# A change to a kernel

A Trainium2 kernel in raw Bass for eight cores. Each change is traced through the code before it is run; then its result is given, and at the end why.

## The inputs

From the reference program:

~~~python
kernel_name = 'mk_recurrent_d2_jaxref_r8_6f845b'
~~~

The reference program's inputs, by name, type and shape, before any split over the cores:

~~~text
L0_attn_x: float32 [4, 512, 256]
L0_attn_Wq: float32 [256, 256]
L0_attn_Wk: float32 [256, 256]
L0_attn_Wv: float32 [256, 256]
L0_attn_Wo: float32 [256, 256]
L0_attn_bo: float32 [256]
L0_ffn_gate_W_packed: int32 [2048, 128]
L0_ffn_gate_scales: float32 [2048, 8]
L0_ffn_up_W_packed: int32 [2048, 128]
L0_ffn_up_scales: float32 [2048, 8]
L0_ffn_down_W_packed: int32 [256, 1024]
L0_ffn_down_scales: float32 [256, 64]
L1_attn_w_q: float32 [256, 2048]
L1_attn_b_q: float32 [2048]
L1_attn_w_k: float32 [256, 2048]
L1_attn_b_k: float32 [2048]
L1_attn_w_v: float32 [256, 2048]
L1_attn_b_v: float32 [2048]
L1_attn_w_o: float32 [2048, 256]
L1_attn_b_o: float32 [256]
L1_ffn_gate_w: float32 [16, 256]
L1_ffn_expert_bias: float32 [16]
L1_ffn_w1: float32 [16, 256, 176]
L1_ffn_w2: float32 [16, 176, 256]
L1_ffn_w3: float32 [16, 256, 176]
L1_ffn_sw1: float32 [256, 352]
L1_ffn_sw2: float32 [352, 256]
L1_ffn_sw3: float32 [256, 352]
~~~

## The kernel

This version passes the check below. Parts that the changes do not touch are left out, as marked.

~~~python
from contextlib import ExitStack
import concourse.bass as bass
import numpy as np
from concourse import mybir
F32 = mybir.dt.float32
F16 = mybir.dt.float16
BF16 = mybir.dt.bfloat16
I32 = mybir.dt.int32
U16 = mybir.dt.uint16
U8 = mybir.dt.uint8
FP8 = mybir.dt.float8e3
ALU = mybir.AluOpType
ACT = mybir.ActivationFunctionType
AX = mybir.AxisListType
P = 128
B, T, D = 4, 512, 256
CORES = 8
SHARERS = CORES // B
NT = T // P
OWN = T // SHARERS
NO = OWN // P
DC = D // P
H0, HD0 = 16, 16
# ... lines 24 to 35 left out
STACK = 3 * HD0
ROWS = STACK + 2
SHIFT = 64.0
SHIFT_PAIR = float(np.full(2, SHIFT, np.float16).view(np.float32)[0])
VCOL, VLO, VPAD = 2 * HD0 + 1, HD0 + 1, 2 * HD0 + 2
KEYPLACE = {0: (0, 0, 0), 1: (1, 0, T), 3: (1, 3 * P, T + 3 * P), 2: (2, 0, 2 * T)}
PTW = 2 * T + 2 * P
ROWPLACE = {3: (0, 0), 2: (1, 0), 0: (1, 3 * P), 1: (2, 0)}
# ... lines 44 to 46 left out
    first = t // SHARERS * SHARERS * P + t % SHARERS
# ... lines 48 to 50 left out
        self.sem, self.n = sem, 0
# ... lines 52 to 56 left out
def split_product(pe, out, lhs, rhs, start, stop):
    mm = None
    n = len(lhs)
    for c in range(n):
        for i, (a, b) in enumerate(((0, 0), (0, 1), (1, 0))):
            mm = pe.matmul(out, lhs[c][a], rhs[c][b], start=start and c == 0 and i == 0,
                           stop=stop and c == n - 1 and i == 2, skip_group_check=True)
    return mm
# ... lines 65 to 68 left out
class LayerNorm:
    def __init__(self, nc, ctx, tag, x, xT, ident, eps_tile, banks, interleaved, xn, parts):
        sb = lambda n, s, d: ctx.enter_context(nc.sbuf_tensor(f"{n}_{tag}", s, d))
        sem = lambda n: ctx.enter_context(nc.semaphore(f"{n}_{tag}"))
        self.x, self.ident, self.banks, self.interleaved, self.xn, self.parts = x, ident, banks, interleaved, xn, parts
# ... lines 74 to 149 left out
        sb = lambda name, shape, dt, c=ctx: c.enter_context(nc.sbuf_tensor("s_" + name, shape, dt))
        stored = ctx.enter_context(nc.semaphore("output_stored"))
        x = sb("x", [P, NT, D], F32)
        xT = sb("xT", [P, 2, DC, T], F16)
        ident, ident_b = sb("ident", [P, P], F16), sb("ident_b", [P, P], BF16)
        zeros = sb("zeros", [P, P], F16)
        eps_tile = sb("eps", [P, 1], F32)
        mine = sb("mine", [P, SHARERS], F32)
        bqkv = [sb(f"b{n}1", [P, H1], F32) for n in "qkv"]
        psum = [ctx.enter_context(nc.psum_tensor(f"bank{i}", [P, 512], F32)) for i in range(8)]
# ... lines 160 to 171 left out
STAGE = 1024
HALF0 = MLP // 2
CODE_SCALE = 2.0 ** 14
GROUPS, SPREAD = 8, P // 8
LOADS = 2
class Fp4Buffers:
    def __init__(self, nc, ctx):
        sb = lambda n, s, d: ctx.enter_context(nc.sbuf_tensor("fp4_" + n, s, d))
        self.codes = [sb(f"codes{m}", [P, MLP], I32) for m in range(3)]
        self.scales = [[sb(f"scale_{n}{m}", [P, MLP], dt) for m in range(3)] for n, dt in (("hi", BF16), ("lo", F16))]
        self.packed = sb("packed", [P, 2, HALF0], U16)
        self.code, self.sign = sb("code", [P, 2, HALF0], U16), sb("sign", [P, 2, HALF0], U16)
        self.each = sb("each", [P, 3, P], F32)
        self.each_hi, self.each_lo = sb("each_hi", [P, 3, P], BF16), sb("each_lo", [P, 3, P], F16)
def layer0(nc, A, x, xT, mine, ident, ident_b, zeros, eps_tile, fp4, wqk1, wv1, bqkv, psum):
    SC = HD0 ** -0.5
    with ExitStack() as c:
        sb = lambda n, s, d, cc=c: cc.enter_context(nc.sbuf_tensor("b0_" + n, s, d))
        sem = lambda n: c.enter_context(nc.semaphore("b0_" + n))
# ... lines 191 to 193 left out
        wqkv = sb("wqkv", [P, 2, DC, 3 * D], F16)
# ... lines 195 to 199 left out
        qs, ks = sb("qs", [P, H0 // 2, T], F16), sb("ks", [P, H0 // 2, T], F16)
        vs = sb("vs", [P, NT, H0, VPAD], F16)
        nm = sb("nm", [P, 4, 2, 2, NT], F32)
        nmp = sb("nmp", [P, 4, 2, 2, 2, NT], F16)
        nmT = sb("nmT", [32, 4, P], F16)
        ex = sb("ex", [P, 2, PTW], F32)
        pT = sb("pT", [P, 2, 2, PTW], F16)
        g4 = sb("g4", [P, 4, T], F32)
        gsq, ga, gt, gb = (g4[:, i, :] for i in range(4))
# ... lines 209 to 220 stand in the diff
        early.close()
        o = sb("o", [P, NT, D], F32)
        orec, osum = sb("orec", [P, NT, 2], F32), sb("osum", [P, NT, 2, HD0], F32)
        oparts = sb("oparts", [P, 2, NT, P], F16)
        oT = sb("oT", [P, DC, 2, T], F16)
        flat = pT[:, :, :, :].rearrange("p a b w -> p (a b w)")
# ... lines 227 to 237 stand in the diff
        codes_loaded = [sem(f"codes_loaded{u}") for u in range(LOADS)]
        scales_loaded = [sem(f"scales_loaded{u}") for u in range(LOADS)]
# ... lines 240 to 247 stand in the diff
            sem(n) for n in ("st_mm", "exp_done", "p_hi", "p_lo", "av_mm", "o_read", "o_done"))
        o_lo, ot_mm, ot_done, wo_mm = (sem(n) for n in ("o_lo", "ot_mm", "ot_done", "wo_mm"))
        g_mm, u_mm, sq_r, ga_r, gt_r, gb_r, gp_r, h_hi, h_lo, d_mm = (
            sem(n) for n in ("g_mm", "u_mm", "sq", "ga", "gt", "gb", "gp", "h_hi", "h_lo", "d_mm"))
# ... lines 252 to 258 stand in the diff
        def piece_parts(i):
            w, m = pieces[i]
            cols = slice(0, STAGE)
            return (wqk1[:, m, 0, cols], wqk1[:, m, 1, cols]) if w == "wqk" else (wv1[:, 0, m, cols], wv1[:, 1, m, cols])
# ... lines 263 to 269 left out
        def w_target(u, nib):
            m, half = UNITS[u]
            cols = slice(half * HALF0, (half + 1) * HALF0)
            if m < 2:
                return wffn[m][:, 0, nib, cols], wffn[m][:, 1, nib, cols]
# ... lines 275 to 280 stand in the diff
        def hidden_lo(eng, s):
            eng.wait_ge(gp_r, s + 1)
            eng.wait_ge(h_hi, s + 1)
            eng.tensor_tensor(hT[:, s % 2, 1, :], gp[:, :], hT[:, s % 2, 0, :], ALU.subtract).then_inc(h_lo, 1)
# ... lines 285 to 288 left out
        def probs_hi(eng, h):
            eng.wait_ge(exp_done, 3 * h + 3)
            if h >= 2:
                eng.wait_ge(av_mm, h - 1)
            if h < P_HI_ON_ACT:
                ins = eng.activation(pT[:, h % 2, 0, :], ex[:, h % 2, :], ACT.Copy)
            else:
# ... lines 296 to 302 stand in the diff
        TURN_STEP = 14
        START_FILL = (14, 2, 7)
        NORM_FILL = 32
        with nc.Block() as block:
            @block.sync
            def _(sp):
# ... lines 309 to 311 left out
                def load_codes(u):
                    m, half = UNITS[u]
                    cols = slice(half * HALF0, (half + 1) * HALF0)
                    if u >= LOADS:
                        sp.wait_ge(codes_loaded[u % LOADS], 16 * (u // LOADS))
                    sp.dma_start(fp4.codes[m][:, cols], A[f"codes{m}"][:, cols]).then_inc(codes_loaded[u % LOADS], 16)
                def spread_scales(u):
                    m, half = UNITS[u]
                    cols = slice(half * HALF0, (half + 1) * HALF0)
                    if u >= LOADS:
                        sp.wait_ge(scales_loaded[u % LOADS], 32 * (u // LOADS))
# ... lines 323 to 346 stand in the diff
                        r = 64 * par + STACK
                        sp.dma_start(qs[r:r + 2, 2 * g:2 * g + 2, :].rearrange("a m (t q) -> a (m t) q", q=P),
                                     nmT[16 * par:16 * par + 16, g, :]).then_inc(nm_rows[g], 16)
# ... lines 350 to 372 stand in the diff
                maxima_in(1)
                maxima_in(2)
                sp.wait_ge(w_done, 4 * len(UNITS))
                sp.wait_ge(qkvo_lo, 4)
                for i, (w, m) in enumerate(pieces):
                    if i >= 2:
                        sp.wait_ge(a_lo[i % 2], i // 2)
                    sp.dma_start(stage[:, i % 2, :], A["wqk1" if w == "wqk" else "wv1"][
                        m * P:(m + 1) * P, 0:STAGE]).then_inc(a_loaded[i % 2], 16)
                    if i == 1:
                        maxima_in(3)
# ... lines 384 to 391 stand in the diff
                for m in (ident, ident_b, causal, causal_t, zeros):
                    pool.memset(m[:, :], 0.0).then_inc(made, 1)
                pool.wait_ge(made, 6)
                for m in (ident, ident_b):
                    pool.affine_select(out=m[:, :], in_=m[:, :], compare_op=ALU.not_equal, fill=1.0, base=0,
                                       pattern=[[-1, P]], channel_multiplier=1).then_inc(made, 1)
                for m, sign in ((causal[:, T - P:T], 1), (causal_t[:, :], -1)):
                    pool.affine_select(out=m, in_=m, compare_op=ALU.is_ge, fill=MASKED, base=0,
                                       pattern=[[-sign, P]], channel_multiplier=sign).then_inc(made, 1)
# ... lines 401 to 417 stand in the diff
                    h = s - 1
# ... lines 419 to 429 left out
            def _(pe):
                def fill(bank, n):
                    zeros4 = zeros[:, :].rearrange("p (a q) -> p a q", a=1).broadcast_to([P, NT, P])
                    for _ in range(n):
                        pe.matmul(bank[:, :].rearrange("p (a q) -> p a q", a=NT), zeros[:, :], zeros4, start=True, stop=True,
                                  skip_group_check=True)
# ... lines 436 to 448 stand in the diff
                            mm = pe.matmul(X[b][:, col:col + w], q[:, i * P:(i + 1) * P], k[:, 0:w], start=True,
                                           stop=True, skip_group_check=True)
                        mm.then_inc(m_mm, 1)
                def maxima_rows(g):
# ... lines 453 to 466 stand in the diff
                            col = KEYPLACE[kb][1]
                            w = T - kb * P
                            pe.matmul(X[b][:, col:col + w], ks[first:first + ROWS, row, kb * P:(kb + 1) * P],
                                      qs[first:first + ROWS, row, kb * P:T], start=n == 0, stop=False,
                                      skip_group_check=True)
                    for b in range(3):
                        for kb in BANKKEYS[b]:
                            col = KEYPLACE[kb][1]
                            mm = pe.matmul(X[b][:, col:col + P], ident_b[:, :], causal_t[:, :], start=False, stop=True,
                                           skip_group_check=True)
                        mm.then_inc(st_mm, 1)
                def weighted(h):
# ... lines 479 to 484 stand in the diff
                        pe.wait_ge(ot_done, 1)
                    for t in range(NT):
                        col = (t * 2 + h % 2) * VCOL
                        for kb in range(t + 1):
                            src = KEYPLACE[kb][2] + (t - kb) * P
                            for a, w in ((0, VCOL), (1, VLO)):
                                mm = pe.matmul(O[:, col:col + w], pT[:, h % 2, a, src:src + P], vs[:, kb, h, 0:w],
                                               start=kb == 0 and a == 0, stop=kb == t and a == 1, skip_group_check=True)
                    mm.then_inc(av_mm, 1)
                def hidden(m, s):
                    bank, done = ((GB, g_mm), (UB, u_mm))[m]
                    if s % 8 == 0:
# ... lines 497 to 502 stand in the diff
                def down(s, tiles):
                    if s % 8 == 0:
                        pe.wait_ge(w_done, 4 * ((s // 8) * 3 + 3))
                    pe.wait_ge(h_lo, s + 1)
                    for t in tiles:
                        mm = split_product(pe, FB[t // 2][:, (t % 2) * D:(t % 2 + 1) * D],
# ... lines 509 to 511 left out
                def output_turn(cc, pairs_read):
                    pe.wait_ge(o_lo, cc + 1)
                    pe.wait_ge(o_read, pairs_read)
                    for a in range(2):
                        for t in range(NT):
                            mm = pe.transpose(TURN[:, (a * NT + t) * P:(a * NT + t + 1) * P], oparts[:, a, t, :], ident[:, :])
                    mm.then_inc(ot_mm, 1)
                pe.wait_ge(made, 10)
                for j in range(2):
                    fill(FB[0], START_FILL[j])
                    ln.tensor(pe, j)
# ... lines 523 to 548 stand in the diff
                    late = h % 4 == 0 and f >= 0
                    if 0 <= h < H0 and not late:
# ... lines 551 to 553 left out
                    if s == H0 + 1:
# ... lines 555 to 562 stand in the diff
                        hidden(1, f)
# ... lines 564 to 600 left out
                    elif 0 <= f - 1 and s != TURN_STEP:
                        down(f - 1, range(NT))
            @block.scalar
# ... lines 604 to 610 stand in the diff
                def unit_pack(u):
                    m, half = UNITS[u]
                    act.wait_ge(codes_loaded[u % LOADS], 16 * (u // LOADS + 1))
                    if u >= 2:
                        act.wait_ge(code_ready, u - 1)
                    act.activation(fp4.packed[:, u % 2, :],
                                   fp4.codes[m][:, half * HALF0:(half + 1) * HALF0].bitcast(U8)[:, 0:4 * HALF0:4],
                                   ACT.Copy).then_inc(pack_done, 1)
# ... lines 619 to 625 left out
                act.activation(fp4.each[:, :, :], fp4.each[:, :, :], ACT.Copy, scale=CODE_SCALE).then_inc(each_split[0], 1)
                act.wait_ge(each_split[0], 1)
                act.activation(fp4.each_hi[:, :, :], fp4.each[:, :, :], ACT.Copy).then_inc(each_split[0], 1)
# ... lines 629 to 655 stand in the diff
                        if h >= 2:
                            act.wait_ge(p_lo, h - 1)
                        for b, (c0, c1) in enumerate(((0, T), (T, 2 * T), (2 * T, PTW))):
# ... lines 659 to 676 left out
                    for u in late_units(s - 1):
                        if u + 1 < len(UNITS):
                            unit_pack(u + 1)
                    for i in piece_steps(s):
# ... lines 681 to 686 stand in the diff
                            act.wait_ge(gb_r, f)
                        act.activation(gt, ga, ACT.Tanh, scale=GELU_K * GELU_C).then_inc(gt_r, 1)
# ... lines 689 to 702 left out
            def _(dve):
                done = Count(bits)
                def unit_bits(u):
                    byte = fp4.packed[:, u % 2, :]
                    dve.wait_ge(pack_done, u + 1)
                    if u:
                        dve.wait_ge(w_done, 4 * u)
                    for nib, (mask, up, sign, top) in enumerate(((0x07, 9, 0x08, 12), (0x70, 5, 0x80, 8))):
                        done(dve.tensor_scalar(fp4.code[:, nib, :], byte, mask, up, ALU.bitwise_and, ALU.logical_shift_left))
# ... lines 712 to 726 stand in the diff
                        dve.wait_ge(m_mm, 3 * h + b + 1)
                        for i in BANKROWS[b]:
                            col = ROWPLACE[i][1]
                            w = (i + 1) * P
                            ins = dve.tensor_tensor_reduce(out=masked[:, b * T + col:b * T + col + w], in0=X[b][:, col:col + w],
                                                           in1=causal[:, T - w:T], scale=-1.0, scalar=-MASKED,
                                                           op0=ALU.add, op1=ALU.min,
                                                           accum_out=nm[:, g, par, m, i:i + 1])
                        ins.then_inc(max_done, 1)
                    if h % 4 == 3:
                        flat = nm[:, g].rearrange("p r m t -> p r (m t)")
                        parts = nmp[:, g].rearrange("p r a m t -> p r a (m t)")
                        dve.wait_ge(max_done, 3 * h + 3)
                        done(dve.tensor_scalar(parts[:, :, 0, :], flat, 1.0 / SHIFT, None, ALU.mult))
                        done.wait(dve)
                        dve.scalar_tensor_tensor(out=parts[:, :, 1, :], in0=flat, scalar=1.0 / SHIFT, in1=parts[:, :, 0, :],
                                                 op0=ALU.mult, op1=ALU.subtract).then_inc(nmp_done, 1)
                o4 = O[:, 0:NT * 2 * VCOL].rearrange("p (t h e) -> p t h e", t=NT, e=VCOL)
                def output_begin(hp):
                    dve.wait_ge(av_mm, 2 * hp + 2)
# ... lines 747 to 754 stand in the diff
                    done.wait(dve)
                    dve.tensor_tensor(osum[:, :, :, :], osum[:, :, :, :], o4[:, :, :, VLO:VCOL], ALU.add).then_inc(o_read, 1)
# ... lines 757 to 760 left out
                def output_parts(cc):
# ... lines 762 to 764 left out
                    half = o[:, :, cc * P:(cc + 1) * P]
# ... lines 766 to 771 stand in the diff
                for j in range(2):
                    ln.vector_shift(dve, j)
                    ln.normalise(dve, j)
                ln.low(dve, 0)
# ... lines 776 to 795 stand in the diff
                        probs_hi(dve, h)
                    if s == H0 + 1:
                        output_begin(H0 // 2 - 1)
                    f = s - FLAG
                    if 0 <= f < NCH0:
# ... lines 801 to 803 left out
                        dve.scalar_tensor_tensor(out=ga, in0=gsq, scalar=1.0 / GELU_C, in1=GB[:, :],
                                                 op0=ALU.add, op1=ALU.mult).then_inc(ga_r, 1)
# ... lines 806 to 813 stand in the diff
                            dve.wait_ge(gp_r, f)
                        dve.scalar_tensor_tensor(out=gb, in0=gt, scalar=1.0, in1=GB[:, :],
                                                 op0=ALU.add, op1=ALU.mult).then_inc(gb_r, 1)
                        dve.wait_ge(u_mm, f + 1)
                        dve.wait_ge(gb_r, f + 1)
                        if f:
                            dve.wait_ge(h_lo, f)
                        dve.scalar_tensor_tensor(out=gp[:, :], in0=gb, scalar=0.5, in1=UB[:, :],
                                                 op0=ALU.mult, op1=ALU.mult).then_inc(gp_r, 1)
# ... lines 823 to 831 stand in the diff
                        output_parts(0)
                    if s == STEPS - 1:
# ... lines 834 to 843 stand in the diff
                def twice_silu(i):
# ... lines 845 to 872 left out
SHARE_ROWS = SHARE_LO + E + 1
# ... lines 874 to 879 left out
class Pieces:
    def __init__(self, nc, ctx, A, wqk, wv, wo, experts):
        sem = lambda n: ctx.enter_context(nc.semaphore(n))
        self.A, self.wqk, self.wv, self.wo, self.experts = A, wqk, wv, wo, experts
        self.stage = ctx.enter_context(nc.sbuf_tensor("s_stage_pieces", [P, 2, PIECE1], F32))
        self.loaded = [sem(f"piece_loaded{i}") for i in range(2)]
# ... lines 886 to 891 left out
        self.early = H1
# ... lines 893 to 895 left out
        kind, k = self.order[i][0:2]
        A, full = self.A, self.stage[:, i % 2, :]
        if kind in ("wqk", "wv"):
# ... lines 899 to 936 left out
    bank = psum[(0, 4)[m] + n % 2]
    for u, ch in enumerate(PAIRS[n]):
        mm = split_product(pe, bank[:, u * OWN:(u + 1) * OWN],
                           [[experts.w13[m][:, a, c2, ch * P:(ch + 1) * P] for a in range(2)] for c2 in range(DC)],
                           [[xo[:, a, c2, :] for a in range(2)] for c2 in range(DC)], True, True)
    return mm
def attention1(nc, A, xT, xo, mine, ident, ident_b, zeros, wqk, wv, wo, bqkv, experts, pieces, psum):
    SC = HD1 ** -0.5
    NI = H1
    KEYS = [BLOCK * (j + 1) for j in range(NO)]
    FILLS = (1, 0)
# ... lines 948 to 952 left out
    with ExitStack() as c:
        sb = lambda n, s, d: c.enter_context(nc.sbuf_tensor("a_" + n, s, d))
        sem = lambda n: c.enter_context(nc.semaphore("a_" + n))
# ... lines 956 to 965 left out
        idle = sb("idle", [P, 1], F32)
# ... lines 967 to 969 left out
        SB, TB, JB, AO, FB = psum[0:2], psum[2:4], psum[4:6], psum[6], psum[7]
# ... lines 971 to 973 left out
        LOGITS, TURN = AO[:, OWN:OWN + NO * E], AO[:, OWN:2 * OWN].bitcast(F16)
        LOGITS_STEP, SHARE_STEP = 2, 11
        wg32, wg = sb("wg32", [P, DC, E], F32), sb("wg", [P, 2, DC, E], F16)
        bias = sb("bias", [P, E], F32)
# ... lines 978 to 990 left out
        s_mm, biased, exp_done = sem("s_mm"), sem("bias_ready"), sem("exp_done")
# ... lines 992 to 995 left out
        made, mask_done = sem("made"), sem("mask_done")
# ... lines 997 to 1251 left out
                def maxima(n, f):
                    i = FILLS[f]
                    w = KEYS[i]
                    dve.wait_ge(s_mm, n * 2 + f + 1)
                    if n == 0:
                        dve.wait_ge(mask_done, 1)
                    if f == 0 and n >= 2:
                        dve.wait_ge(exp_done, n * 2 - 2)
                        dve.wait_ge(pn_lo, n - 1)
                    dve.tensor_tensor_reduce(out=ex[:, n % 2, PCOL[i]:PCOL[i] + w], in0=SB[f][:, 0:w],
                                             in1=unseen.rearrange("p a k -> p (a k)")[:, 2 * BLOCK - w:2 * BLOCK],
                                             scale=-SC, scalar=-MASKED, op0=ALU.add, op1=ALU.min,
                                             accum_out=nbias[:, n % 2, i:i + 1]).then_inc(biased, 1)
# ... lines 1265 to 1363 left out
        sb = lambda n, s, d: c.enter_context(nc.sbuf_tensor("m_" + n, s, d))
        sem = lambda n: c.enter_context(nc.semaphore("m_" + n))
# ... lines 1366 to 1369 left out
        GB, CB, UB, FB = psum[0:2], psum[2:4], psum[4:6], psum[6]
# ... lines 1371 to 1499 left out
        codes, scales = i[f"L0_ffn_{name}_W_packed"], i[f"L0_ffn_{name}_scales"]
# ... lines 1501 to 1552 left out
~~~

## The check

Each version is built for the chip and then run in the instruction-level simulator with its race detector on. The run must end, and the outputs must be finite and agree with the reference within bounds. A version can fail by a data race, a semaphore race, a deadlock, NaN or inf, wrong values, a read of memory that it has not written, or a refusal by the build. The simulator fills memory that was never written with NaN and refuses most reads of bytes that still belong to an earlier tile. The race detector takes semaphore waits and drains, with what follows from them, as order. Queue order serves between TensorE's matmuls and transposes, except in the row-tile case below; on another engine it does not order a compute instruction's write after an earlier compute instruction's read, whatever the distance. It also counts as data races, when nothing orders them, two engines on one PSUM bank and 32-partition quadrant, reads included; two matmuls from different row tiles of one tiling mode into one bank and quadrant; and two Pool instructions in which different Q7 cores both read or both write the same 16 partitions, the cores being counted from each operand's start partition. A wait on an engine's compute instruction covers its earlier compute instructions. Most reads of SBUF or PSUM bytes last written under another tensor's name are refused, padding included.

## Change 1, to the kernel above

~~~diff
--- before.py
+++ after.py
@@ -209,12 +209,14 @@
         et, eb = g4[:, 0:2, :], g4[:, 2:4, :]
         gp = sb("gp", [P, T], F32)
         idle = sb("idle", [P, 1], F32)
+        shift_rows = sb("shift_rows", [P, 2], F32)
         hT = sb("hT", [P, 2, 2, T], F16)
         early = ExitStack()
         qst = ex[:, :, :].rearrange("p a w -> p (a w)")[:, 0:DC * 3 * D].rearrange("p (c n) -> p c n", c=DC)
         ost = gp[:, :].rearrange("p (c n) -> p c n", c=DC)
         bost = stage[0:1, 0, 0:D]
         raw = sb("raw", [P, 2, 4, T], F16, early)
+        pick = sb("pick", [P, 2, 2, P // HD0, 4, HD0], F16, early)
         xn = hT[:, :, :, :].rearrange("p a b t -> p (a b t)").bitcast(F32).rearrange("p (j t d) -> p j t d", j=2, d=D)
         xn_parts = sb("xn_parts", [P, 2, 2, 2, DC, P], F16, early)
         ln = LayerNorm(nc, early, "ln0", x, xT, ident, eps_tile, psum[4:6], True, xn, xn_parts)
@@ -227,11 +229,13 @@
         xn1 = flat[:, 0:4 * T].bitcast(F32).rearrange("p (j t d) -> p j t d", j=2, d=D)
         parts1 = flat[:, 4 * T:8 * T].rearrange("p (j a t c q) -> p j a t c q", j=2, a=2, t=2, c=DC)
         ln1 = LayerNorm(nc, c, "ln1", x, xT, ident, eps_tile, psum[4:6], False, xn1, parts1)
-        scr = nc.dram_tensor("qk_stacks", [4, P // HD0, STACK, T], F16, kind="Internal").ap()
+        scr = nc.dram_tensor("qk_stacks", [2, P // HD0, STACK, T], F16, kind="Internal").ap()
         rows = [nc.dram_tensor(f"scale_rows_{n}", [3, GROUPS, MLP], dt, kind="Internal").ap()
                 for n, dt in (("hi", BF16), ("lo", F16))]
         X, O, GB, UB, FB = psum[0:3], psum[3], psum[4], psum[5], psum[6:8]
         TURN = O[:, :].bitcast(F16)
+        def nm_bank(g):
+            return TURN if g else FB[1][:, :].bitcast(F16)
         x_loaded = [sem(f"x_loaded{j}") for j in range(2)]
         qk_loaded, vo_loaded, biases, other, made = (
             sem(n) for n in ("qk_loaded", "vo_loaded", "biases_loaded", "other_loaded", "constants_made"))
@@ -240,8 +244,9 @@
         each_loaded, each_split, each_out = sem("each_loaded"), [sem(f"each_part{a}") for a in range(2)], sem("each_out")
         pack_done, bits, code_ready, w_done = sem("packed"), sem("bits"), sem("code_ready"), sem("w_done")
         qkvo_hi, qkvo_lo = sem("qkvo_hi"), sem("qkvo_lo")
-        qk_mm, raw_hi, raw_lo, v_mm, v_hi, v_lo = (sem(n) for n in ("qk_mm", "raw_hi", "raw_lo", "v_mm", "v_hi", "v_lo"))
-        spilled, stacked = [sem(f"spilled{i}") for i in range(4)], [sem(f"stacked{i}") for i in range(2)]
+        qkv_mm, qkv_hi, qkv_lo, picks_made = (sem(n) for n in ("qkv_mm", "qkv_hi", "qkv_lo", "picks_made"))
+        tile_mm, tile_on_dve, tile_on_act = (sem(n) for n in ("tile_mm", "tile_on_dve", "tile_on_act"))
+        spilled, stacked = [sem(f"spilled{i}") for i in range(2)], sem("stacked")
         m_mm, max_done, nmp_done, nm_mm, nmT_done = (sem(n) for n in ("m_mm", "max", "nm_parts", "nm_mm", "nmT"))
         nm_rows = [sem(f"nm_rows{g}") for g in range(4)]
         st_mm, exp_done, p_hi, p_lo, av_mm, o_read, o_done = (
@@ -252,7 +257,10 @@
         x_done = [sem(f"x_done{i}") for i in range(2)]
         e_t, e_q = (sem(n) for n in ("e_tanh", "e_q"))
         a_loaded, a_hi, a_lo = [sem(f"a_loaded{i}") for i in range(2)], sem("a_hi"), [sem(f"a_lo{i}") for i in range(2)]
-        CHUNK_ORDER = (0, 2, 1, 3)
+        O_, GB_, UB_, FB0_, FB1_ = psum[3:8]
+        QKV = [("chunk", 0, O_), ("chunk", 2, FB1_), ("chunk", 1, GB_), ("chunk", 3, UB_),
+               ("values", 0, FB0_), ("values", 1, O_)]
+        TILE_BANKS = (UB_, FB0_, O_, FB1_, GB_, UB_, FB0_, O_)
         UNITS = [(m, half) for half in range(2) for m in range(3)]
         pieces = [("wqk", m) for m in range(2 * DC)] + [("wv", m) for m in range(DC)]
         PIECES_FROM = 12
@@ -275,6 +283,17 @@
             v = wdown[:, :, :, :].rearrange("p a (j n) d -> p a n j d", n=2)
             j = slice(half * NCH0 // 4, (half + 1) * NCH0 // 4)
             return v[:, 0, nib, j, :], v[:, 1, nib, j, :]
+        def unit_weights(eng, u, nib):
+            m, half = UNITS[u]
+            cols = slice(half * HALF0, (half + 1) * HALF0)
+            eng.wait_ge(code_ready, u + 1)
+            eng.wait_ge(scales_loaded[u % LOADS], 32 * (u // LOADS + 1))
+            shaped = (lambda ap: ap) if m < 2 else (lambda ap: ap.rearrange("p (j d) -> p j d", d=D))
+            for a, target in enumerate(w_target(u, nib)):
+                eng.tensor_tensor(target, shaped(fp4.code[:, nib, :].bitcast(F16)), shaped(fp4.scales[a][m][:, cols]),
+                                  ALU.mult).then_inc(w_done, 1)
+        def maxima_heads(s):
+            return {0: (), 1: (4,), 2: (5, 6), 3: (7,)}.get(s, (s + LEAD,) if s + LEAD < H0 else ())
         def head_place(h):
             return h % 2 * 64, h // 2
         P_HI_ON_ACT = 12
@@ -296,7 +315,7 @@
                 ins = eng.tensor_copy(pT[:, h % 2, 0, :], ex[:, h % 2, :])
             ins.then_inc(p_hi, 1)
         def late_units(s):
-            return {0: [1], 1: [2], 4: [3], 6: [4], 8: [5]}.get(s, [])
+            return {1: [2], 4: [3], 6: [4], 8: [5]}.get(s, [])
         FLAG = 2
         LEAD = 4
         STEPS = NCH0 + FLAG + 1
@@ -323,24 +342,17 @@
                     for a in range(2):
                         src = rows[a][m][:, cols].rearrange("g (r n) -> g r n", r=1).broadcast_to([GROUPS, SPREAD, HALF0])
                         sp.dma_start(fp4.scales[a][m][:, cols], src).then_inc(scales_loaded[u % LOADS], 16)
-                def stack(half):
-                    for i in (2 * half, 2 * half + 1):
-                        ch = CHUNK_ORDER[i]
-                        sp.wait_ge(raw_hi, i + 1)
-                        for slot in ((0, 2), (0, 1))[ch // 2]:
-                            sp.dma_start(scr[ch][:, slot * HD0:(slot + 1) * HD0, :], raw[:, 0, ch, :]).then_inc(spilled[ch], 16)
-                        slot = (1, 2)[ch // 2]
-                        sp.wait_ge(raw_lo, i + 1)
-                        sp.dma_start(scr[ch][:, slot * HD0:(slot + 1) * HD0, :], raw[:, 1, ch, :]).then_inc(spilled[ch], 16)
-                    for i in (2 * half, 2 * half + 1):
-                        ch = CHUNK_ORDER[i]
-                        dst = (qs, ks)[ch // 2]
-                        sp.wait_ge(spilled[ch], 3 * 16)
-                        if half == 0 and ch // 2:
-                            sp.wait_ge(made, 13)
-                        for par in range(2):
-                            sp.dma_start(dst[64 * par:64 * par + STACK, half * 4:half * 4 + 4, :],
-                                         scr[ch].rearrange("(m par) r t -> par r m t", par=2)[par]).then_inc(stacked[half], 16)
+                def spill(i, a):
+                    sp.wait_ge((qkv_hi, qkv_lo)[a], 3 + i)
+                    for slot in (((0, 2), (0, 1))[i] if a == 0 else ((1,), (2,))[i]):
+                        sp.dma_start(scr[i][:, slot * HD0:(slot + 1) * HD0, :], raw[:, a, 2 * i + 1, :]).then_inc(spilled[i], 16)
+                def stack(i):
+                    sp.wait_ge(spilled[i], 3 * 16)
+                    if i:
+                        sp.wait_ge(made, 13)
+                    for par in range(2):
+                        sp.dma_start((qs, ks)[i][64 * par:64 * par + STACK, 4:8, :],
+                                     scr[i].rearrange("(m par) r t -> par r m t", par=2)[par]).then_inc(stacked, 16)
                 def maxima_in(g):
                     sp.wait_ge(nmT_done, g + 1)
                     for par in range(2):
@@ -350,23 +362,27 @@
                 sp.dma_start(fp4.each[:, :, :], A["scales"].rearrange("p (m n) -> p m n", m=3)).then_inc(each_loaded, 16)
                 w0 = A["wqkv0"].rearrange("(c p) n -> p c n", p=P)
                 sp.dma_start(qst[:, :, 0:2 * D], w0[:, :, 0:2 * D]).then_inc(qk_loaded, 16)
+                load_codes(0)
                 sp.dma_start(qst[:, :, 2 * D:3 * D], w0[:, :, 2 * D:3 * D]).then_inc(vo_loaded, 16)
-                sp.dma_start(ost, A["wo0"].rearrange("(c p) n -> p c n", p=P)).then_inc(vo_loaded, 16)
-                load_codes(0)
-                load_codes(1)
                 for a, part in enumerate((fp4.each_hi, fp4.each_lo)):
                     sp.wait_ge(each_split[a], 2 - a)
                     sp.dma_start(rows[a].rearrange("m g (s n) -> (g s) m n", n=P), part[:, :, :]).then_inc(each_out, 16)
                 sp.wait_ge(each_out, 32)
                 spread_scales(0)
+                sp.dma_start(ost, A["wo0"].rearrange("(c p) n -> p c n", p=P)).then_inc(other, 16)
                 sp.dma_start(mine[:, :], A["mine"]).then_inc(other, 16)
                 sp.dma_start(bost, A["bo0"]).then_inc(other, 16)
-                stack(0)
+                load_codes(1)
                 spread_scales(1)
                 load_codes(2)
+                for i in range(2):
+                    spill(i, 0)
+                maxima_in(0)
                 spread_scales(2)
-                stack(1)
-                maxima_in(0)
+                for i in range(2):
+                    spill(i, 1)
+                for i in range(2):
+                    stack(i)
                 for u in range(3, len(UNITS)):
                     load_codes(u)
                     spread_scales(u)
@@ -384,8 +400,7 @@
                 for dst, n in zip(bqkv, "qkv"):
                     sp.dma_start(dst[:, :], A[f"b{n}1"]).then_inc(biases, 16)
                 sp.wait_ge(biases, 3 * 16)
-                for half in range(2):
-                    sp.wait_ge(stacked[half], 4 * 16)
+                sp.wait_ge(stacked, 4 * 16)
             @block.gpsimd
             def _(pool):
                 pool.memset(eps_tile[:, :], EPS).then_inc(made, 1)
@@ -401,17 +416,24 @@
                 pool.memset(vs[:, :, :, HD0:VLO], 1.0).then_inc(made, 1)
                 for n, first in enumerate((32, 96)):
                     pool.wait_ge(made, 11 + n)
-                    pool.memset(ks[first:first + 32, :, :].bitcast(F32), SHIFT_PAIR).then_inc(made, 1)
+                    pool.memset(ks[first:first + 32, 4:8, :].bitcast(F32), SHIFT_PAIR).then_inc(made, 1)
                 pool.wait_ge(made, 13)
                 pool.memset(ones[:, :], 1.0).then_inc(made, 1)
+                pool.memset(pick[:, :, :, :, :, :], 0.0).then_inc(picks_made, 1)
+                pool.wait_ge(picks_made, 1)
+                by_head = ident[:, :].rearrange("p (h d) -> p h d", d=HD0)
+                for qk, a, slot in ((0, 0, 0), (0, 1, 1), (0, 0, 2), (1, 0, 0), (1, 0, 1), (1, 1, 2)):
+                    pool.tensor_copy(pick[:, qk, a, :, slot, :], by_head).then_inc(picks_made, 1)
                 pool.wait_ge(each_split[0], 2)
                 pool.tensor_tensor(fp4.each_lo[:, :, :], fp4.each[:, :, :], fp4.each_hi[:, :, :],
                                    ALU.subtract).then_inc(each_split[1], 1)
-                for i, (cols, loaded, count) in enumerate(((slice(0, 2 * D), qk_loaded, 16), (slice(2 * D, 3 * D), vo_loaded, 32))):
+                for i, (cols, loaded, count) in enumerate(((slice(0, 2 * D), qk_loaded, 16), (slice(2 * D, 3 * D), vo_loaded, 16))):
                     pool.wait_ge(loaded, count)
                     pool.wait_ge(qkvo_hi, i + 1)
                     pool.tensor_tensor(wqkv[:, 1, :, cols], qst[:, :, cols], wqkv[:, 0, :, cols],
                                        ALU.subtract).then_inc(qkvo_lo, 1)
+                for nib in range(2):
+                    unit_weights(pool, 0, nib)
                 pool.wait_ge(qkvo_hi, 3)
                 pool.tensor_tensor(wo[:, 1, :, :], ost, wo[:, 0, :, :], ALU.subtract).then_inc(qkvo_lo, 1)
                 for s in range(STEPS):
@@ -436,13 +458,17 @@
                 def maxima_scores(h):
                     first, row = head_place(h)
                     q, k = qs[first:first + STACK, row, :], ks[first:first + STACK, row, :]
-                    if h % 8 == 0:
-                        pe.wait_ge(stacked[h // 8], 4 * 16)
+                    if h < 8:
+                        pe.wait_ge(tile_on_dve, 1)
+                        pe.wait_ge(tile_on_act, 2 * (h // 2) + 1)
+                    elif h == 8:
+                        pe.wait_ge(stacked, 4 * 16)
+                    keys_behind = {4: 0, 5: 1, 6: 1}.get(h, h - LEAD - 1)
                     for b in range(3):
                         if h:
                             pe.wait_ge(max_done, 3 * (h - 1) + b + 1)
-                        if h > LEAD:
-                            pe.wait_ge(exp_done, 3 * (h - LEAD - 1) + b + 1)
+                        if keys_behind >= 0:
+                            pe.wait_ge(exp_done, 3 * keys_behind + b + 1)
                         for i in BANKROWS[b]:
                             col = ROWPLACE[i][1]
                             w = (i + 1) * P
@@ -453,14 +479,16 @@
                     pe.wait_ge(nmp_done, g + 1)
                     if g:
                         pe.wait_ge(o_read, 2 * g - 1)
-                    pe.transpose(TURN[0:32, 0:P], nmp[:, g].rearrange("p r a m t -> p (r a m t)"),
+                    else:
+                        pe.wait_ge(tile_on_act, 3)
+                    pe.transpose(nm_bank(g)[0:32, 0:P], nmp[:, g].rearrange("p r a m t -> p (r a m t)"),
                                  ident[:, :]).then_inc(nm_mm, 1)
                 def key_scores(h):
                     first, row = head_place(h)
                     if h % 4 == 0:
                         pe.wait_ge(nm_rows[h // 4], 32)
                     for b in range(3):
-                        pe.wait_ge(max_done, 3 * min(h + LEAD, H0 - 1) + b + 1)
+                        pe.wait_ge(max_done, 3 * (h + LEAD - 1 if h < 2 else min(h + LEAD, H0 - 1)) + b + 1)
                         if h + LEAD >= H0:
                             pe.wait_ge(exp_done, 3 * (h - 1) + b + 1)
                         for n, kb in enumerate(BANKKEYS[b]):
@@ -479,6 +507,8 @@
                     pe.wait_ge(p_lo, h + 1)
                     if h % 2 == 0 and h:
                         pe.wait_ge(o_read, h // 2)
+                    elif h == 0:
+                        pe.wait_ge(tile_on_act, 7)
                     if h % 4 in (0, 2):
                         pe.wait_ge(nmT_done, min((h + 2) // 4 + 1, 4))
                     if h + 2 == TURN_STEP:
@@ -497,6 +527,8 @@
                         pe.wait_ge(w_done, 4 * ((s // 8) * 3 + m + 1))
                     if s:
                         pe.wait_ge((gb_r, gp_r)[m], s)
+                    else:
+                        pe.wait_ge(tile_on_act, (4, 5)[m])
                     split_product(pe, bank[:, :],
                                   [[wffn[m][:, a, c2, s * P:(s + 1) * P] for a in range(2)] for c2 in range(DC)],
                                   [[xT[:, a, c2, :] for a in range(2)] for c2 in range(DC)], True, True).then_inc(done, 1)
@@ -523,26 +555,44 @@
                 fill(FB[0], START_FILL[2])
                 pe.wait_ge(qkvo_lo, 1)
                 ln.wait_copied(pe)
-                QB = (psum[0], psum[1], psum[2], psum[3])
-                for i, ch in enumerate(CHUNK_ORDER):
-                    col = (ch // 2) * D + (ch % 2) * P
-                    split_product(pe, QB[i][:, :],
-                                  [[wqkv[:, a, c2, col:col + P] for a in range(2)] for c2 in range(DC)],
-                                  [[xT[:, a, c2, :] for a in range(2)] for c2 in range(DC)], True, True).then_inc(qk_mm, 1)
-                pe.wait_ge(qkvo_lo, 2)
-                for t in range(NT):
-                    mm = split_product(pe, (GB, UB)[t // 2][:, (t % 2) * D:(t % 2 + 1) * D],
-                                       [[xT[:, a, c2, t * P:(t + 1) * P] for a in range(2)] for c2 in range(DC)],
-                                       [[wqkv[:, a, c2, 2 * D:3 * D] for a in range(2)] for c2 in range(DC)], True, True)
-                    if t % 2:
-                        mm.then_inc(v_mm, 1)
-                for f in range(2):
-                    pe.matmul(FB[f][:, :], zeros[:, :], xT[:, 0, 0, :], start=True, stop=False, skip_group_check=True)
-                pe.wait_ge(raw_lo, 4)
-                pe.wait_ge(v_lo, 2)
+                def projection(i):
+                    kind, n, bank = QKV[i]
+                    if i == 3:
+                        pe.wait_ge(tile_on_dve, 1)
+                    elif i > 3:
+                        pe.wait_ge(tile_on_act, i - 3)
+                    if kind == "values":
+                        for t in (2 * n, 2 * n + 1):
+                            mm = split_product(pe, bank[:, (t % 2) * D:(t % 2 + 1) * D],
+                                               [[xT[:, a, c2, t * P:(t + 1) * P] for a in range(2)] for c2 in range(DC)],
+                                               [[wqkv[:, a, c2, 2 * D:3 * D] for a in range(2)] for c2 in range(DC)], True, True)
+                    else:
+                        col = (n // 2) * D + (n % 2) * P
+                        mm = split_product(pe, bank[:, :],
+                                           [[wqkv[:, a, c2, col:col + P] for a in range(2)] for c2 in range(DC)],
+                                           [[xT[:, a, c2, :] for a in range(2)] for c2 in range(DC)], True, True)
+                    mm.then_inc(qkv_mm, 1)
+                def stack_tile(i):
+                    row, qk = i // 2, i % 2
+                    pe.wait_ge(qkv_lo, (1, 2, 2, 2, 3, 4, 5, 6)[i])
+                    for a in range(2):
+                        mm = pe.matmul(TILE_BANKS[i][:, :], pick[:, qk, a, 2 * row:2 * row + 2].rearrange("p h s d -> p (h s d)"),
+                                       raw[:, a, 2 * qk, :], start=a == 0, stop=a == 1, skip_group_check=True)
+                    mm.then_inc(tile_mm, 1)
+                for i in range(3):
+                    projection(i)
+                pe.wait_ge(picks_made, 7)
+                for i in range(4):
+                    stack_tile(i)
                 for h in range(LEAD):
                     maxima_scores(h)
+                    if h == 1:
+                        pe.wait_ge(qkvo_lo, 2)
+                    if h < 3:
+                        projection(3 + h)
                 maxima_rows(0)
+                for i in range(4, 8):
+                    stack_tile(i)
                 for s in range(STEPS):
                     h = s - 1
                     f = s - FLAG
@@ -555,8 +605,13 @@
                         weighted(h - 1)
                     if 0 <= h < H0 and late:
                         key_scores(h)
-                    if s + LEAD < H0:
-                        maxima_scores(s + LEAD)
+                    if s == 1:
+                        pe.wait_ge(tile_on_act, 6)
+                        pe.wait_ge(nmT_done, 1)
+                        for f2 in range(2):
+                            pe.matmul(FB[f2][:, :], zeros[:, :], xT[:, 0, 0, :], start=True, stop=False, skip_group_check=True)
+                    for m in maxima_heads(s):
+                        maxima_scores(m)
                     if s % 4 == 0 and 0 < s < H0:
                         maxima_rows(s // 4)
                     if 0 <= f < NCH0:
@@ -604,7 +659,7 @@
             def _(act):
                 def maxima_out(g):
                     act.wait_ge(nm_mm, g + 1)
-                    act.activation(nmT[:, g, :], TURN[0:32, 0:P], ACT.Copy).then_inc(nmT_done, 1)
+                    act.activation(nmT[:, g, :], nm_bank(g)[0:32, 0:P], ACT.Copy).then_inc(nmT_done, 1)
                 def piece_hi(i):
                     act.wait_ge(a_loaded[i % 2], 16 * (i // 2 + 1))
                     act.activation(piece_parts(i)[0], stage[:, i % 2, :], ACT.Copy).then_inc(a_hi, 1)
@@ -629,27 +684,44 @@
                 act.wait_ge(qk_loaded, 16)
                 act.activation(wqkv[:, 0, :, 0:2 * D], qst[:, :, 0:2 * D], ACT.Copy).then_inc(qkvo_hi, 1)
                 ln.copy_out(act, 0)
-                act.wait_ge(vo_loaded, 32)
+                unit_pack(0)
+                act.wait_ge(vo_loaded, 16)
                 act.activation(wqkv[:, 0, :, 2 * D:3 * D], qst[:, :, 2 * D:3 * D], ACT.Copy).then_inc(qkvo_hi, 1)
-                for i, ch in enumerate(CHUNK_ORDER):
-                    act.wait_ge(qk_mm, i + 1)
-                    act.activation(raw[:, 0, ch, :], psum[i][:, :], ACT.Copy,
-                                   scale=SC if ch < 2 else 1.0).then_inc(raw_hi, 1)
-                    if i == 2:
-                        unit_pack(0)
-                for i in range(2):
-                    act.wait_ge(v_mm, i + 1)
-                    act.activation(vs[:, 2 * i:2 * i + 2, :, 0:HD0],
-                                   (GB, UB)[i][:, :].rearrange("p (t h d) -> p t h d", t=2, d=HD0),
-                                   ACT.Copy).then_inc(v_hi, 1)
+                def projected_hi(i):
+                    kind, n, bank = QKV[i]
+                    act.wait_ge(qkv_mm, i + 1)
+                    if kind == "chunk":
+                        ins = act.activation(raw[:, 0, n, :], bank[:, :], ACT.Copy, scale=SC if n < 2 else 1.0)
+                    else:
+                        ins = act.activation(vs[:, 2 * n:2 * n + 2, :, 0:HD0],
+                                             bank[:, :].rearrange("p (t h d) -> p t h d", t=2, d=HD0), ACT.Copy)
+                    ins.then_inc(qkv_hi, 1)
+                def tile_out(i):
+                    row, qk = i // 2, i % 2
+                    act.wait_ge(tile_mm, i + 1)
+                    if qk:
+                        ins = act.activation(ks[:, row, :], TILE_BANKS[i][:, :], ACT.Identity, bias=shift_rows[:, 1:2])
+                    else:
+                        ins = act.activation(qs[:, row, :], TILE_BANKS[i][:, :], ACT.Copy)
+                    ins.then_inc(tile_on_act, 1)
+                for i in range(3):
+                    projected_hi(i)
+                act.wait_ge(picks_made, 9)
+                for i in range(1, 4):
+                    tile_out(i)
+                projected_hi(3)
                 unit_pack(1)
+                projected_hi(4)
+                act.wait_ge(other, 48)
                 act.activation(wo[:, 0, :, :], ost, ACT.Copy).then_inc(qkvo_hi, 1)
-                act.wait_ge(other, 32)
+                projected_hi(5)
                 act.activation(bo[:, 0, :], bost, ACT.Copy).then_inc(qkvo_hi, 1)
+                act.activation(idle[:, :], eps_tile[:, :], ACT.Exp)
+                maxima_out(0)
+                for i in range(4, 8):
+                    tile_out(i)
                 for k in range(SHARERS):
                     act.activation(own[:, k, :], ident[:, :], ACT.Copy, scale=mine[:, k:k + 1]).then_inc(qkvo_hi, 1)
-                act.activation(idle[:, :], eps_tile[:, :], ACT.Exp)
-                maxima_out(0)
                 for s in range(STEPS):
                     h = s - 1
                     if 0 <= h < H0:
@@ -681,6 +753,8 @@
                         piece_hi(i)
                     if 0 <= h < P_HI_ON_ACT:
                         probs_hi(act, h)
+                    if s == 1:
+                        unit_pack(2)
                     if 0 <= f < NCH0:
                         act.wait_ge(ga_r, f + 1)
                         if f:
@@ -712,15 +786,6 @@
                         done(dve.tensor_scalar(fp4.sign[:, nib, :], byte, sign, top, ALU.bitwise_and, ALU.logical_shift_left))
                     done.wait(dve)
                     dve.tensor_tensor(fp4.code[:, :, :], fp4.code[:, :, :], fp4.sign[:, :, :], ALU.bitwise_or).then_inc(code_ready, 1)
-                def unit_weights(u, nib):
-                    m, half = UNITS[u]
-                    cols = slice(half * HALF0, (half + 1) * HALF0)
-                    dve.wait_ge(code_ready, u + 1)
-                    dve.wait_ge(scales_loaded[u % LOADS], 32 * (u // LOADS + 1))
-                    shaped = (lambda ap: ap) if m < 2 else (lambda ap: ap.rearrange("p (j d) -> p j d", d=D))
-                    for a, target in enumerate(w_target(u, nib)):
-                        dve.tensor_tensor(target, shaped(fp4.code[:, nib, :].bitcast(F16)), shaped(fp4.scales[a][m][:, cols]),
-                                          ALU.mult).then_inc(w_done, 1)
                 def maxima(h):
                     g, par, m = h // 4, h % 2, h % 4 // 2
                     for b in range(3):
@@ -747,8 +812,8 @@
                     if hp:
                         dve.wait_ge(o_done, hp)
                     else:
-                        for ch in CHUNK_ORDER:
-                            dve.wait_ge(spilled[ch], 3 * 16)
+                        for i in range(2):
+                            dve.wait_ge(spilled[i], 3 * 16)
                     done(dve.reciprocal(orec[:, :, :], o4[:, :, :, HD0]))
                     done(dve.tensor_copy(osum[:, :, :, :], o4[:, :, :, 0:HD0]))
                 def output_end(hp):
@@ -766,6 +831,11 @@
                     done(dve.tensor_copy(oparts[:, 0], half))
                     done.wait(dve)
                     dve.tensor_tensor(oparts[:, 1], half, oparts[:, 0], ALU.subtract).then_inc(o_lo, 1)
+                dve.wait_ge(made, 8)
+                dve.tensor_reduce(out=shift_rows[:, 0:1], in_=ident[:, :].rearrange("p (b r) -> p b r", b=2)[:, :, STACK:P // 2],
+                                  op=ALU.add, axis=AX.XY).then_inc(picks_made, 1)
+                dve.wait_ge(picks_made, 8)
+                dve.tensor_scalar(shift_rows[:, 1:2], shift_rows[:, 0:1], SHIFT, None, ALU.mult).then_inc(picks_made, 1)
                 for j in range(2):
                     ln.vector_stats(dve, j, x_loaded[j], 16)
                     ln.vector_moments(dve, j)
@@ -776,20 +846,28 @@
                 ln.high(dve, 1)
                 ln.low(dve, 1)
                 ln.copy_out(dve, 1)
-                for i, ch in enumerate(CHUNK_ORDER):
-                    dve.wait_ge(raw_hi, i + 1)
-                    dve.scalar_tensor_tensor(out=raw[:, 1, ch, :], in0=psum[i][:, :], scalar=SC if ch < 2 else 1.0,
-                                             in1=raw[:, 0, ch, :], op0=ALU.mult, op1=ALU.subtract).then_inc(raw_lo, 1)
+                def projected_lo(i):
+                    kind, n, bank = QKV[i]
+                    dve.wait_ge(qkv_hi, i + 1)
+                    if kind == "chunk":
+                        ins = dve.scalar_tensor_tensor(out=raw[:, 1, n, :], in0=bank[:, :], scalar=SC if n < 2 else 1.0,
+                                                       in1=raw[:, 0, n, :], op0=ALU.mult, op1=ALU.subtract)
+                    else:
+                        tiles = slice(2 * n, 2 * n + 2)
+                        ins = dve.tensor_tensor(vs[:, tiles, :, VLO:VCOL],
+                                                bank[:, :].rearrange("p (t h d) -> p t h d", t=2, d=HD0),
+                                                vs[:, tiles, :, 0:HD0], ALU.subtract)
+                    ins.then_inc(qkv_lo, 1)
                 unit_bits(0)
                 for i in range(2):
-                    dve.wait_ge(v_hi, i + 1)
-                    dve.tensor_tensor(vs[:, 2 * i:2 * i + 2, :, VLO:VCOL],
-                                      (GB, UB)[i][:, :].rearrange("p (t h d) -> p t h d", t=2, d=HD0),
-                                      vs[:, 2 * i:2 * i + 2, :, 0:HD0], ALU.subtract).then_inc(v_lo, 1)
-                for nib in range(2):
-                    unit_weights(0, nib)
+                    projected_lo(i)
+                dve.wait_ge(tile_mm, 1)
+                dve.tensor_copy(qs[:, 0, :], TILE_BANKS[0][:, :]).then_inc(tile_on_dve, 1)
                 for h in range(LEAD):
                     maxima(h)
+                for i in range(2, 6):
+                    projected_lo(i)
+                unit_bits(1)
                 for s in range(STEPS):
                     h = s - 1
                     if P_HI_ON_ACT <= h < H0:
@@ -806,8 +884,11 @@
                     if s == H0 + 1:
                         output_end(H0 // 2 - 1)
                         output_parts(1)
-                    if s + LEAD < H0:
-                        maxima(s + LEAD)
+                    for m in maxima_heads(s):
+                        maxima(m)
+                    if s == 1:
+                        for nib in range(2):
+                            unit_weights(dve, 1, nib)
                     if 0 <= f < NCH0:
                         dve.wait_ge(gt_r, f + 1)
                         if f:
@@ -823,9 +904,9 @@
                     if 0 <= h - 1 < H0 - 1 and (h - 1) % 2:
                         output_begin((h - 1) // 2)
                         output_end((h - 1) // 2)
-                    if s == 1:
+                    if s == 3:
                         dve.wait_ge(qkvo_lo, 3)
-                        dve.wait_ge(other, 32)
+                        dve.wait_ge(other, 48)
                         dve.wait_ge(qkvo_hi, 4)
                         dve.tensor_tensor(bo[:, 1, :], bost, bo[:, 0, :], ALU.subtract).then_inc(qkvo_lo, 1)
                     if s == 10:
@@ -834,10 +915,10 @@
                         hidden_lo(dve, f - 1)
                         piece_lo(dve, len(pieces) - 1)
                     for u in late_units(s - 1):
-                        unit_weights(u, 1)
+                        unit_weights(dve, u, 1)
                     for u in late_units(s):
                         unit_bits(u)
-                        unit_weights(u, 0)
+                        unit_weights(dve, u, 0)
                     for i in piece_steps(s):
                         if i < len(pieces) - 1:
                             piece_lo(dve, i)
~~~

### Trace

1. The diff, in order.
   - Buffers: adds `shift_rows` [P,2] F32 and `pick` F16 (in `early`). `scr` shrinks to two stacks. `nm_bank` puts group 0 in FB[1].
   - Semaphores: `qkv_mm/hi/lo`, `picks_made`, `tile_mm`, `tile_on_dve` and `tile_on_act` replace the raw and v ones. `stacked` becomes a single semaphore.
   - `QKV` and `TILE_BANKS` assign banks 3 to 7. `unit_weights` takes an engine. `maxima_heads` is new, and unit 1 leaves `late_units`.
   - SP: `spill` and `stack` for the odd chunks. The `ost` load moves from `vo_loaded` to `other`, which now totals 48.
   - Pool: the `ks` memset is limited to rows 4:8. A `pick` memset and six copies are added, and `unit_weights(pool, 0, nib)`.
   - PE: `projection`, `stack_tile`, new waits in the maxima, key, weighted and hidden parts, and later FB clears.
   - ACT: `projected_hi`, `tile_out`, moved `unit_pack` calls.
   - DVE: the `shift_rows` computation, `projected_lo`, `unit_weights(dve, 1, nib)`, and bo low at s==3.

2. SP loads. `other` receives `ost`, `mine` and `bost`, 16 each. Its printed waits, on ACT and DVE, are both for 48, the total, so no partial count is trusted. `vo_loaded` receives one DMA, and both waits ask 16. These close.

3. SP spills. `spill(i, 0)` waits `qkv_hi` 3+i. For i=0 that is 3, after QKV[2] = chunk 1. For i=1 it is 4, after chunk 3. It reads `raw[:, a, 2*i+1]`, which is chunk 1 or 3. Each `spilled[i]` gets two hi DMAs and one lo, so 48, which is what `stack` waits for. `stacked` gets 2 x 2 x 16 = 64 and PE waits 4*16. The counts agree.

4. Could `maxima_in(0)` before the lo spills deadlock? It needs `nmT_done` 1, from ACT after `projected_hi(5)`. PE issues `projection(5)` at h=2, waiting `tile_on_act` 2. ACT has run `tile_out` 1 to 3 by then, which need `tile_mm` 4. No step of that chain needs a lo spill. It closes.

5. Banks. Tile 0 goes to UB, read by DVE; `projection(3)` on UB waits `tile_on_dve` 1. Tile 1 goes to FB0; `projection(4)` waits `tile_on_act` 1. Tile 2 goes to O; `projection(5)` waits 2. Tile 3 goes to FB1; `maxima_rows(0)` transposes into FB[1] after `tile_on_act` 3. Tile 4 on GB waits `qkv_lo` 3, so chunk 1 has been read. Tile 5 on UB waits 4, tile 6 on FB0 waits 5, tile 7 on O waits 6. `hidden` at s=0 waits 4 for GB (tile 4 out) and 5 for UB (tile 5 out). The FB clears wait `tile_on_act` 6 and `nmT_done` 1. Each handover has its wait.

6. Heads. For h < 8, `tile_on_act` 2*(h//2)+1 is 1, 3, 5, 7: for row 1, tiles 2 and 3 give act counts 2 and 3. Row 0 has q from DVE and k as act 1. Rows 2 and 3 need 5 and 7. These match.

7. `w_done` now has two producers. Pool gives four for unit 0. `unit_bits(1)` on DVE waits `w_done` 4 before DVE's own increments for unit 1, so the producers are ordered. `qkvo_lo` is alike: DVE waits for 3 before adding its own.

8. New operands. `pick` spans 1024 F16 per partition, and the copies take `by_head` from `ident`, SBUF to SBUF, legal on Pool. Its matmul use selects two heads x 4 slots x 16 = 128 columns. `shift_rows` gets the row sum of `ident` over columns 48 to 63 of each half, times 64: that puts SHIFT on partitions 48–63 and 112–127. The added region is sensible, and ones at `qs` come by DMA for the same rows.

9. `picks_made` also has more than one producer, so its counts need the same test as step 7. Pool runs `pool.memset(pick...).then_inc(picks_made, 1)`, then `pool.wait_ge(picks_made, 1)`, then six `tensor_copy(...).then_inc(picks_made, 1)`: seven from Pool. DVE runs `dve.wait_ge(made, 8)`, `tensor_reduce(...).then_inc(picks_made, 1)`, `dve.wait_ge(picks_made, 8)` and `tensor_scalar(...).then_inc(picks_made, 1)`: two more, total nine.

10. Is anything ordering DVE's first increment after Pool's seven? Its only printed wait is `made` 8. Counting Pool: eps is 1, five memsets make 6, and the two identity `affine_select` instructions make 8. After that Pool still has the two causal masks, the `vs` memset, the `ks` memsets and `ones` before it reaches the `pick` memset. The reduce is at the head of the DVE section, ahead of the layer norm. Its increment can therefore come first, and very probably does.

11. The count by hand: DVE's reduce raises `picks_made` to 1. Pool then issues the `pick` memset and meets `wait_ge(picks_made, 1)` at once, with the memset still running. The copies write bytes inside the memset's range. The wait meant for the memset can be met by either of two unordered increments.

12. PE's `pe.wait_ge(picks_made, 7)` is also below the total. Reduce + memset + five copies is 7, so the sixth copy, `pick[:, 1, 1, :, 2, :]`, may be outstanding when `stack_tile(1)` reads `pick` with qk=1, a=1. The waits for 8 and 9 are sound, since each equals everything that can have been issued by then; PE and Pool do not use them.

13. Could another wait order PE behind DVE so that 7 is safe? PE waiting on layer-norm results implies the DVE reduce ran, which makes the miscount more likely rather than ruling it out: 7 then stands for only six Pool increments. DVE's `tensor_scalar`, by contrast, cannot count early, since it waits for 8, and the layer norm sits behind it in the DVE queue. PE passes `ln.wait_copied` before its wait for 7; how far that waits on DVE lies in left-out lines. If it does, it may shield PE, but it does nothing for Pool's wait for 1.

14. Weighing. Banks, DMA counts and waits for the new tiles close. The shared `picks_made` does not: Pool's wait for 1 can be met by the memset or by the DVE reduce, with no order between them. The consequence would also be an unordered overlapping write in `pick`, but the ambiguous wait comes before that write. The forecast is a semaphore race, with a data race on `pick` as the nearest alternative.

Verdict before the run: it fails with a semaphore race (chance of passing: 8 in 100).

### Result

The version failed with a semaphore race.

~~~text
SemaphoreRace: Pool (I-167) waits for semaphore $153 b0_picks_made >= 1, which can be met by DVE (I-2097) (incremented it to 1) and also by Pool (I-165) (incremented it to 2): on hardware the wait may pass after either.
~~~

## Trying a fix

Steps 9 to 11 found this fault: DVE (I-2097) is the `tensor_reduce`, Pool (I-165) the `pick` memset, Pool (I-167) the instruction waiting for `picks_made` 1. A repair must take DVE's two increments off that semaphore; PE's count of 7 from step 12 is then Pool's alone.

~~~diff
--- before.py
+++ after.py
@@ -246,4 +246,5 @@
         qkvo_hi, qkvo_lo = sem("qkvo_hi"), sem("qkvo_lo")
         qkv_mm, qkv_hi, qkv_lo, picks_made = (sem(n) for n in ("qkv_mm", "qkv_hi", "qkv_lo", "picks_made"))
+        shift_made = sem("shift_made")
         tile_mm, tile_on_dve, tile_on_act = (sem(n) for n in ("tile_mm", "tile_on_dve", "tile_on_act"))
         spilled, stacked = [sem(f"spilled{i}") for i in range(2)], sem("stacked")
@@ -707,5 +708,5 @@
                 for i in range(3):
                     projected_hi(i)
-                act.wait_ge(picks_made, 9)
+                act.wait_ge(shift_made, 2)
                 for i in range(1, 4):
                     tile_out(i)
@@ -834,7 +835,7 @@
                 dve.wait_ge(made, 8)
                 dve.tensor_reduce(out=shift_rows[:, 0:1], in_=ident[:, :].rearrange("p (b r) -> p b r", b=2)[:, :, STACK:P // 2],
-                                  op=ALU.add, axis=AX.XY).then_inc(picks_made, 1)
-                dve.wait_ge(picks_made, 8)
-                dve.tensor_scalar(shift_rows[:, 1:2], shift_rows[:, 0:1], SHIFT, None, ALU.mult).then_inc(picks_made, 1)
+                                  op=ALU.add, axis=AX.XY).then_inc(shift_made, 1)
+                dve.wait_ge(shift_made, 1)
+                dve.tensor_scalar(shift_rows[:, 1:2], shift_rows[:, 0:1], SHIFT, None, ALU.mult).then_inc(shift_made, 1)
                 for j in range(2):
                     ln.vector_stats(dve, j, x_loaded[j], 16)
~~~

Each semaphore now has one producer: Pool brings `picks_made` to 7, DVE brings `shift_made` to 2, and ACT waits for both DVE steps before using the bias. The change dropped more semaphores than it and this patch add. A hidden second fault remains possible: `gp` is rewritten at s == 2, before the moved wait for `qkvo_lo` 3, and is likely ordered behind Pool's read of `ost` only through `p_lo` and PE. The other printed counts close. Chance of passing: 77 in 100.

The patched version failed with a data race.

~~~text
RaceCondition: Single-core race (core 0)
WRITE(b0_gp) without proper synchronization with prior op READ(b0_gp) which is Pool instruction #34, but this WRITE is only synchronized with Pool instructions through #33.
Prior Instruction I-190 :  PL TensorTensor wait:S[b0_qkvo_hi]>=3 out=[dt.float16@b0_wo_set+512:[[1024, 128], [1, 512]]] in=[dt.float32@b0_gp_set:[[512, 128], [1, 512]], dt.float16@b0_wo_set:[[1024, 128], [1, 512]]] op=AluOpType.subtract  update:S[b0_qkvo_lo]++1
[cut]
~~~

### A second try, on top of the first

The first fault is gone; the run shows another that it hid. Prior instruction I-190, Pool #34, is the `wo[:, 1]` subtract: it reads `ost`, a view of `gp`, waits for `qkvo_hi` 3 and raises `qkvo_lo`. The writer's own line is cut; by the printed code it is likely DVE's first `gp` product, at s == 2 with f == 0. Before change 1, DVE's wait for `qkvo_lo` 3 stood at s == 1. Moving it to s == 3 set the race off: until then DVE is covered only through Pool #33, likely by way of `w_done` 4, which the preceding `unit_weights(pool, 0, nib)` completes. The repair can supply that wait before the first `gp` write. Placed there, the bo subtract can stay at s == 3.

~~~diff
--- before.py
+++ after.py
@@ -901,4 +901,6 @@
                         if f:
                             dve.wait_ge(h_lo, f)
+                        else:
+                            dve.wait_ge(qkvo_lo, 3)
                         dve.scalar_tensor_tensor(out=gp[:, :], in0=gb, scalar=0.5, in1=UB[:, :],
                                                  op0=ALU.mult, op1=ALU.mult).then_inc(gp_r, 1)
~~~

Pool's third `qkvo_lo` increment is attached to the read of `ost`, so a wait for 3 orders the first `gp` write after it; later `gp` writes follow in DVE order. DVE's own fourth increment comes after this wait, so the count stays unambiguous. The subtract needs only ACT's `wo` copy, issued before the step loop, so no cycle appears. What remains is a further hidden race in a reused buffer or bank, or wrong values. Chance of passing: 80 in 100.

The patched version passed the check.

The run confirms both mends, though not on a chip. The first adds no wait: it splits the count, so that Pool's wait for 1 can be met only by the `pick` memset, and DVE no longer waits for Pool's seven `picks_made` increments. The second adds the missing order: it holds DVE until Pool has read `ost`, while the bo subtract stays at s == 3. "A repair must take DVE's two increments off that semaphore" is too strict: a DVE wait for `picks_made` 7 before the reduce would also do, since its increments would then follow all those that Pool's wait for 1 and PE's wait for 7 count. The run of the first try refuted "likely ordered behind Pool's read of `ost` only through `p_lo` and PE", a guess at left-out lines. "The subtract needs only ACT's `wo` copy" is false: in Pool's queue it also follows unit 0's waits for `code_ready` and `scales_loaded`.

## Why change 1 failed

The first message supplies the deciding rule: a wait that different unordered increments can meet is a semaphore race. Before change 1 neither `picks_made` nor a second producer of it existed.

The second fault goes by another rule: a buffer reused through a view may be rewritten by a compute instruction only behind a wait or an explicit drain that covers its last read. `qkvo_lo` 3 is the count that covers Pool's read of `ost`, and change 1 left the first `gp` write ahead of it.

On a chip the early `picks_made` wait itself likely does no harm. Memset and copies both start at partition 0, and the Trainium skill's GPSIMD engine reference says each core starts its next instruction after finishing its share of the last. PE's first read of `pick` is also covered, through `qkv_lo`.

The trace in hindsight. Steps 9 to 11 decided the first failure, by the right cause. False steps:
- Step 8, "`pick` spans 1024 F16 per partition": 2·2·8·4·16 = 2048. Also "ones at `qs` come by DMA for the same rows": the DMA brings `nmT`, the scaled maxima, into two rows per half.
- Step 12, "may be outstanding when `stack_tile(1)` reads": that tile first waits `qkv_lo` 2, incremented by DVE behind its wait for `picks_made` 8, hence after all seven Pool increments.
- Step 13, "makes the miscount more likely": the layer norm follows that same wait for 8, so PE waiting on its results would find all seven Pool increments made. Its appeal to left-out lines was unneeded.

Missed: the diff moves DVE's `qkvo_lo` 3 wait from s == 1 to s == 3, behind the first `gp` write, though `ost` lies in `gp`. Step 1 lists the move as "bo low at s==3" and no step examines it. The run of the first try showed it to be a data race, and the patched version passed with the wait put before that write.

To carry over. When a change lets a second engine increment a semaphore, check for each wait below the total that every increment it does not count is ordered after the wait or after the increments that it counts; then follow the consumer's other waits before claiming that data is read early. When a change moves a wait later, look for every write between the old place and the new one that relied on it, through views of the same buffer too.
